# A change to a kernel

A Trainium2 kernel in raw Bass. Each change is traced through the code before it is run; then its result is given, and at the end why.

## The kernel

This version passes the check below. Parts that the changes do not touch are left out, as marked.

~~~python
from contextlib import ExitStack
import concourse.bass as bass
from concourse import mybir
ALU = mybir.AluOpType
ACT = mybir.ActivationFunctionType
AX = mybir.AxisListType
F32 = mybir.dt.float32
F16 = mybir.dt.float16
U32 = mybir.dt.uint32
P = 128
A_SCALE = 2.0 ** 12
R_SCALE = 2.0 ** 14
V_SCALE = 2.0 ** 10
EPS = 1e-5
HI, LO = 0, 1
def wait_apart(eng, sem, value):
    if not isinstance(value, int):
        value = eng.to_reg(value)
        eng.wait_ge(sem, 1)
    eng.wait_ge(sem, value)
class Steps:
    def __init__(self, eng, sem):
        self.eng, self.sem, self.base, self.n = eng, sem, 0, 0
    def done(self, ins):
        ins.then_inc(self.sem, 1)
# ... lines 26 to 28 left out
    def link(self, ins):
        self.done(ins)
        self.settle()
# ... lines 32 to 42 left out
def graph_layers(nc, xT, x, adj, adjT, tables, theta, w0T, b0, w2, b2, w3, xw_dram, r_dram, out):
    N, F = x.shape
    KB = N // P
    CW = 512
    CH = N // CW
    DIAG = CW // P
    TOP = 4
    UNIT = 4
    LISTED = UNIT * P
    LAG = 2
    GB = 4
    NG = KB // GB
    FAR = 4096.0
    with ExitStack() as ctx:
        def sb(name, shape, dt):
            return ctx.enter_context(nc.sbuf_tensor(name, shape, dt))
        def sem(name):
            return ctx.enter_context(nc.semaphore(name))
        at = sb("at", [P, 2, KB, N], F16)
        slots = sb("slots", [P, UNIT + 1, 2, N], F16)
        row = sb("row", [P, N], F32)
        g_bc = sb("g_bc", [P, N], F32)
        listed_f = sb("listed_f", [P, UNIT, P], F32)
        listed = sb("listed", [P, UNIT, 2, P], F16)
        xb = sb("xb", [P, KB, F], F32)
        x1 = sb("x1", [P, KB, F], F32)
        x1_pair = sb("x1_pair", [P, KB, 2, F], F16)
        node16 = sb("node16", [P, KB], F16)
        list_r = sb("list_r", [P, KB * KB], U32)
        list_at = sb("list_at", [P, KB * KB], U32)
        pick_r = sb("pick_r", [P, UNIT], U32)
        pick_at = sb("pick_at", [P, UNIT], U32)
        more_units = sb("more_units", [P, 1], U32)
        gathered = sb("gathered", [P, TOP, F], F32)
        y0 = sb("y0", [P, F], F32)
        ident = sb("ident", [P, P], F32)
        ident16 = sb("ident16", [P, P], F16)
        ones16 = sb("ones16", [P, P], F16)
        w2_s = sb("w2_s", [P, 2, 2 * F], F32)
        w3_s = sb("w3_s", [P, 2, F], F32)
        bias2 = sb("bias2", [P, F], F32)
# ... lines 84 to 95 left out
        d2 = sb("d2", [P, KB], F32)
        dinv2 = sb("dinv2", [P, KB], F32)
# ... lines 98 to 104 left out
        best = sb("best", [P, 8], F32)
        next_best = sb("next_best", [P, 8], F32)
        next_idx = sb("next_idx", [P, 8], U32)
        gather_idx = sb("gather_idx", [P, TOP], U32)
        stats = sb("stats", [P, GB, 6], F32)
        moments = sb("moments", [P, 2, GB, 2], F32)
        sd = sb("sd", [P, 2, GB], F32)
        rs = sb("rs", [P, 2, GB], F32)
        shift = sb("shift", [P, 2, GB], F32)
# ... lines 114 to 120 stand in the diff
        rows = [flat(slots[:, u]).bitcast(F32) for u in range(2)]
        nat = [slots[:, 2 + u] for u in range(2)]
        r_out = [slots[:, UNIT], row[:, :].bitcast(F16).rearrange("p (u n) -> p u n", u=2)]
        xT_s = g_bc[0:F, :]
        t0_diag, own_t = listed_f[:, 2, :], listed_f[:, 3, :]
# ... lines 126 to 133 stand in the diff
        tables_s = g_bc[:, 0:NT]
        tri_f, iota_f = tables_s[:, 0:P], tables_s[:, P:2 * P]
        base_f, node_f = tables_s[:, 2 * P:2 * P + KB * KB], tables_s[:, 2 * P + KB * KB:NT]
        lower_w, upper_w = 3 * HALF * P // 2, 3 * HALF * KB // 2
        lower = row[:, 0:lower_w].bitcast(F16).rearrange("p (h k c) -> p h k c", h=3, c=P)
        upper = row[:, lower_w:lower_w + upper_w].bitcast(F16).rearrange("p (h k c) -> p h k c", h=3, c=KB)
        at_tab = [NT]
        def tab(width):
            at_tab[0] += width
            return g_bc[:, at_tab[0] - width:at_tab[0]]
# ... lines 144 to 147 left out
        number_f = tab(KB * KB)
        assert at_tab[0] <= N
        place_f = listed_f[:, 0:2, :].rearrange("p b c -> p (b c)")
# ... lines 151 to 155 left out
        def carve_nodes():
            return carve(KB * F).rearrange("p (k f) -> p k f", f=F)
        x2, x3, x1_part = carve_nodes(), carve_nodes(), carve_nodes()
        u_top, u_bot, z_part = carve_nodes(), carve_nodes(), carve_nodes()
        pair2 = carve(KB * F).bitcast(F16).rearrange("p (k u f) -> p k u f", u=2, f=F)
        pair3 = carve(KB * F).bitcast(F16).rearrange("p (k u f) -> p k u f", u=2, f=F)
        ta = carve(GB * F).rearrange("p (k f) -> p k f", f=F)
        tb = carve(GB * F).rearrange("p (k f) -> p k f", f=F)
        x_t = [carve(GB * F) for _ in range(2)]
# ... lines 165 to 196 left out
        lists_ready = sem("lists_ready")
        r_loaded = [sem(f"r_loaded{b}") for b in range(UNIT)]
        listed_loaded = [sem(f"listed_loaded{b}") for b in range(UNIT)]
        listed_hi = sem("listed_hi")
        listed_ready = sem("listed_ready")
        slot_used = [sem(f"slot_used{b}") for b in range(UNIT - 1)]
# ... lines 203 to 206 left out
        row_used = sem("row_used")
        moments_ready = sem("moments_ready")
        sd_ready = sem("sd_ready")
        root_in = sem("root_in")
        root_out = sem("root_out")
        vec_ready = sem("vec_ready")
        mv_ready = sem("mv_ready")
        gdiag_ready = sem("gdiag_ready")
        gbank_ready = sem("gbank_ready")
        g_ready = sem("g_ready")
        idx_ready = sem("idx_ready")
        rows_gathered = sem("rows_gathered")
        x1_ready = sem("x1_ready")
        acc_ready = sem("acc_ready")
        x_ready = sem("x_ready")
        xt_ready = sem("xt_ready")
        xt_copied = sem("xt_copied")
        u_ready = sem("u_ready")
        u_evac = sem("u_evac")
# ... lines 226 to 232 left out
        def a_block(part, k, i):
            return at[:, part, k, bass.ts(i, P)]
# ... lines 235 to 239 left out
        def unit_count(eng):
            eng.wait_ge(units_ready, 1)
            return eng.value_load(more_units[0:1, 0:1], min_val=0, max_val=(KB - 1 + UNIT - 1) // UNIT - 1)
        block = ctx.enter_context(nc.Block())
        @block.sync
        def _(sp):
            sp.dma_start(rows[0], adj[0:P, :]).then_inc(rows_loaded[0], 16)
            sp.dma_start(th[:, :], theta.partition_broadcast(P)).then_inc(const_loaded, 16)
            sp.dma_start(rows[1], adj[P:2 * P, :]).then_inc(rows_loaded[1], 16)
# ... lines 249 to 252 left out
            def row_block(r, u, following=True):
                sp.wait_ge(r_ready, r + 1)
                if following:
                    sp.dma_start(rows[u], adj[bass.ds((r + 2) * P, P), :]).then_inc(rows_loaded[u], 16)
                sp.dma_start(r_dram[bass.ds(r * P, P), :], r_out[u].rearrange("p u n -> p (u n)")) \
# ... lines 258 to 261 left out
            sp.dma_start(xw_dram.rearrange("(k p) f -> p k f", p=P), xw_s).then_inc(xw_stored, 16)
# ... lines 263 to 265 left out
            for half in range(2):
                sp.dma_start(w2_s[half * F:half * F + F, half, :], w2).then_inc(const_loaded, 16)
                sp.dma_start(w3_s[half * F:half * F + F, half, :], w3).then_inc(const_loaded, 16)
# ... lines 269 to 275 left out
            own = slots[:, UNIT].rearrange("p u n -> p (u n)")
            sp.dma_start(own, r_dram[0:P, :]).then_inc(own_loaded, 16)
            with sp.Fori(1, KB) as i:
                sp.wait_ge(own_used, i)
                sp.dma_start(own, r_dram[bass.ds(i * P, P), :]).then_inc(own_loaded, 16)
# ... lines 281 to 287 left out
        def _(pool):
            nc.gpsimd.memset(ones16[:, :], 1.0).then_inc(pool_step, 1)
            pool.wait_ge(pool_step, 1)
            nc.gpsimd.affine_select(out=ident[:, :], in_=ones16[:, :], compare_op=ALU.is_equal, fill=0.0, base=0,
# ... lines 292 to 295 left out
            nc.gpsimd.memset(w3_s[:, :, :], 0.0).then_inc(w_zeroed, 1)
            pool.wait_ge(tables_loaded, 16)
            nc.gpsimd.tensor_copy(tri, tri_f).then_inc(tables_copied, 1)
            nc.gpsimd.tensor_copy(iota16, iota_f).then_inc(tables_copied, 1)
# ... lines 300 to 306 stand in the diff
                    if not first:
                        pool.wait_ge(listed_ready, v * UNIT + (b + 1 - UNIT))
                    nc.gpsimd.tensor_copy(pick_at[:, b:b + 1], list_at[:, bass.ds(slot0 + b, 1)]) \
                        .then_inc(pool_step, 1)
                    wait_apart(pool, pool_step, v * (2 * UNIT) + (2 * b + 3))
                    pool.indirect_dma_start(
# ... lines 313 to 318 stand in the diff
                        else:
                            pool.wait_ge(tile_ready, v * CH)
                    nc.gpsimd.tensor_copy(pick_r[:, b:b + 1], list_r[:, bass.ds(slot0 + b, 1)]) \
                        .then_inc(pool_step, 1)
                    wait_apart(pool, pool_step, v * (2 * UNIT) + (2 * b + 4))
                    pool.indirect_dma_start(
# ... lines 325 to 336 stand in the diff
            for u in range(2):
                pool.wait_ge(r_stored[u], 16 * KB // 2)
            pool.wait_ge(tp_ready[3], KB)
            gather_unit(0)
# ... lines 341 to 350 stand in the diff
            nc.scalar.activation(t01[:, :], th[:, :], ACT.Exp, scale=-1.0).then_inc(exp_done, 1)
            def row_block(r, u, turn):
                late = not (isinstance(r, int) and r < 2)
                act.wait_ge(rows_loaded[u], 16 * turn + 16)
                if late:
# ... lines 356 to 367 stand in the diff
                act.wait_ge(tp_ready[t], r + 1)
                half = t % 2 * KB // 2
                nc.scalar.copy(at[:, t // 2, half:half + KB // 2, bass.ds(r * P, P)],
                               banks[t][:, :].bitcast(F16).rearrange("p (k c) -> p k c", c=P)).then_inc(tp_evac[t], 1)
            row_block(0, 0, 0)
            row_block(1, 1, 0)
            for h in range(2):
                act.wait_ge(xw_ready, h + 1)
                nc.scalar.copy(xw_s[:, h * KB // 2:(h + 1) * KB // 2, :],
                               XW[h][:, :].rearrange("p (k f) -> p k f", f=F)).then_inc(xw_copied, 1)
# ... lines 378 to 380 left out
            act.wait_ge(root_in, 1)
            nc.scalar.activation(droot[:, :], u_s[:, :], ACT.Sqrt).then_inc(root_out, 1)
            more = unit_count(act)
            units, total = more + 1, more * KB + KB
            nc.scalar.copy(sd[:, 1, 0:1], eps_s[:, 0:1]).then_inc(tile_evac, CH)
# ... lines 386 to 391 stand in the diff
                    for k in range(HALF):
                        nc.scalar.activation(lower[:, n % 3, k, :], iota16, ACT.Square,
                                             bias=pos_f[:, n * HALF + k:n * HALF + k + 1]).then_inc(act_step, 1)
                    act_steps += HALF
# ... lines 396 to 407 stand in the diff
                        act.wait_ge(slot_used[b], v)
                    else:
                        act.wait_ge(tile_ready, v * CH)
                act.wait_ge(listed_loaded[b], v * 16 + 16)
                nc.scalar.activation(listed[:, b, HI, :], listed_f[:, b, :], ACT.Copy, scale=A_SCALE) \
                    .then_inc(listed_hi, 1)
            def evacuate_row(v):
                if not (isinstance(v, int) and v == 0):
                    act.wait_ge(row_used, v)
                for c in range(CH):
                    act.wait_ge(tile_ready, v * CH + (c + 1))
                    nc.scalar.copy(row[:, bass.ts(c, CW)], banks[c][:, :]).then_inc(tile_evac, 1)
            def unit(v, after_first=True):
                for b in range(UNIT - 1):
                    split_listed(v + 1, b)
                evacuate_row(v)
                split_listed(v + 1, UNIT - 1)
                if after_first:
                    deviation0(v - 1)
            def deviation0(v):
                act.wait_ge(moments_ready, v + 1)
                nc.scalar.activation(sd[:, 0, 0:1], moments[:, 0, 0, 1:2], ACT.Sqrt, bias=eps_s[:, 0:1]) \
# ... lines 430 to 435 stand in the diff
            deviation0(more * KB + (KB - 2))
            deviation0(more * KB + (KB - 1))
            roots = [2]
            def root(out_ap, in_ap, bias_ap=0.0):
                roots[0] += 1
                act.wait_ge(root_in, roots[0])
                nc.scalar.activation(out_ap, in_ap, ACT.Sqrt, bias=bias_ap).then_inc(root_out, 1)
            def deviation(n):
                root(sd[:, n % 2, :], moments[:, n % 2, :, 1], eps_s[:, 0:1])
            def turn_features(n):
                act.wait_ge(xt_ready, n + 1)
                nc.scalar.copy(x_t[n % 2], banks[2 * (n % 2)][:, 0:GB * F]).then_inc(xt_copied, 1)
            def evacuate_features(n, parts):
                act.wait_ge(u_ready, n + 1)
                g, width = n % NG, F * len(parts)
                u = banks[2 * (n % 2) + 1][:, 0:GB * width].rearrange("p (k f) -> p k f", f=width)
                for at_f, dst in parts:
                    nc.scalar.copy(dst[:, g * GB:g * GB + GB, :], u[:, :, at_f:at_f + F]).then_inc(u_evac, 1)
            deviation(0)
            for g in range(NG):
# ... lines 456 to 458 left out
                evacuate_features(g, [(F, u_bot), (0, u_top)])
# ... lines 460 to 466 left out
            def last_norm(g):
                act.wait_ge(shift_ready, g + 1)
                n = (2 * NG + g) % 2
                for b in range(GB // 2, GB):
                    ins = nc.scalar.activation(x4[:, g * GB + b, :], [ta, tb][n][:, b, :], ACT.Identity,
                                               bias=shift[:, n, b:b + 1], scale=rs[:, n, b:b + 1])
                ins.then_inc(out_act, 1)
# ... lines 474 to 479 left out
        def _(dve):
# ... lines 481 to 483 left out
            def row_block(r, u, turn):
                late = not (isinstance(r, int) and r < 2)
                dve.wait_ge(hi_ready, r + 1)
                scale = c_row[:, bass.ds(r, 1)]
                link(nc.vector.reciprocal(scale, d_scaled[:, bass.ds(r, 1)]))
                nc.vector.tensor_scalar(scale, scale, t1_scaled[:, 0:1], None, ALU.mult).then_inc(c_ready, 1)
                nc.vector.scalar_tensor_tensor(nat[u][:, LO, :], rows[u], A_SCALE, nat[u][:, HI, :],
                                               ALU.mult, ALU.subtract).then_inc(lo_ready, 1)
# ... lines 492 to 500 left out
                nc.vector.tensor_tensor(r_out[u][:, LO, own], own_t, r_out[u][:, HI, own],
                                        ALU.subtract).then_inc(r_ready, 1)
                dve.wait_ge(r_ready, r + 1)
            def evacuate(r, t):
                dve.wait_ge(tp_ready[t], r + 1)
                nc.vector.tensor_copy(at[:, t // 2, KB // 2:KB, bass.ds(r * P, P)],
                                      banks[t][:, :].bitcast(F16).rearrange("p (k c) -> p k c", c=P)) \
                    .then_inc(tp_evac[t], 1)
# ... lines 509 to 513 left out
            link(nc.vector.tensor_scalar(t1_scaled[:, :], t01[:, 1:2], A_SCALE * R_SCALE, None, ALU.mult))
# ... lines 515 to 524 left out
            def root(value):
                value.then_inc(root_in, 1)
                roots[0] += 1
            def wait_root():
                dve.wait_ge(root_out, roots[0])
            def split_vec():
                link(nc.vector.tensor_scalar(vec[:, :], vec[:, :], V_SCALE, None, ALU.mult))
                link(nc.vector.tensor_copy(vec16[:, :, HI], vec[:, :]))
                nc.vector.tensor_tensor(vec16[:, :, LO], vec[:, :], vec16[:, :, HI], ALU.subtract) \
                    .then_inc(vec_ready, 1)
            def matvec_out(n):
                dve.wait_ge(mv_ready, n + 1)
                link(nc.vector.tensor_copy(mv_s[:, :, :], VEC[:, 0:2 * KB].rearrange("p (k t) -> p k t", t=2)))
                link(nc.vector.tensor_tensor(vec[:, :], mv_s[:, :, 0], mv_s[:, :, 1], ALU.add))
                link(nc.vector.tensor_scalar(vec[:, :], vec[:, :], 1.0 / (A_SCALE * V_SCALE), None, ALU.mult))
            root(nc.vector.tensor_scalar(u_s[:, :], d_scaled[:, :], 1.0 / A_SCALE, None, ALU.mult))
            dve.wait_ge(root_in, 1)
            link(nc.vector.tensor_scalar(rdeg[:, :], u_s[:, :], 1.0, 1.0, ALU.add, ALU.max))
# ... lines 543 to 552 left out
            nc.vector.tensor_scalar(pos_f, flags16, -FAR, FAR, ALU.mult, ALU.add).then_inc(tables_ready, 1)
            dve.wait_ge(tables_ready, 1)
            dve.wait_ge(pos_ready, 1)
            link(nc.vector.tensor_tensor(pos_f, pos_f, POS[:, 0:KB * KB], ALU.add))
            link(nc.vector.tensor_reduce(u_s[:, :], COUNTS[:, 0:KB * KB].rearrange("p (r k) -> p r k", k=KB),
                                         AX.X, ALU.add))
            link(nc.vector.tensor_reduce(red[:, 0:1], u_s[:, :], AX.X, ALU.max))
            link(nc.vector.tensor_scalar(red[:, 1:2], red[:, 0:1], float(LISTED), None, ALU.is_gt))
            for n in range(2, (KB - 1 + UNIT - 1) // UNIT):
                link(nc.vector.tensor_scalar(red[:, 2:3], red[:, 0:1], float(LISTED * n), None, ALU.is_gt))
                link(nc.vector.tensor_tensor(red[:, 1:2], red[:, 1:2], red[:, 2:3], ALU.add))
            nc.vector.tensor_copy(more_units[:, :], red[:, 1:2]).then_inc(units_ready, 1)
            link(nc.vector.tensor_scalar(place_f, pos_f, 1.0 / P, -0.498, ALU.mult, ALU.add))
            link(nc.vector.tensor_scalar(place_f, place_f, 1.5 * 2.0 ** 23, None, ALU.add))
            link(nc.vector.tensor_scalar(place_f, place_f, -1.5 * 2.0 ** 23, None, ALU.add))
            link(nc.vector.scalar_tensor_tensor(lower16, place_f, -float(P), pos_f, ALU.mult, ALU.add))
# ... lines 569 to 579 stand in the diff
                if n >= 3:
                    dve.wait_ge(onehot_used, n - 2)
                link(nc.vector.tensor_tensor(upper[:, buf], iota16[:, 0:KB].unsqueeze(1).to_broadcast([P, HALF, KB]),
                                             upper16[:, cols].unsqueeze(2).to_broadcast([P, HALF, KB]),
                                             ALU.is_equal))
                ins = nc.vector.tensor_tensor(upper[:, buf], upper[:, buf],
                                              node16[:, h * HALF:h * HALF + HALF].unsqueeze(2)
                                              .to_broadcast([P, HALF, KB]), ALU.mult)
                if not by_act(n):
                    step.done(ins)
                    ins = nc.vector.tensor_tensor(lower[:, buf], iota16.unsqueeze(1).to_broadcast([P, HALF, P]),
                                                  lower16[:, cols].unsqueeze(2).to_broadcast([P, HALF, P]),
                                                  ALU.is_equal)
                ins.then_inc(onehot_dve, 1)
# ... lines 594 to 609 stand in the diff
            root(nc.vector.scalar_tensor_tensor(d2[:, :], vec[:, :], t01[:, 1:2], d2[:, :], ALU.mult, ALU.add))
            wait_root()
            link(nc.vector.reciprocal(dinv2[:, :], dinv2[:, :]))
            link(nc.vector.tensor_tensor(g_col[:, :], dinv[:, :], dinv2[:, :], ALU.mult))
            step.done(nc.vector.tensor_scalar(g_out[:, :], g_col[:, :], 1.0 / (A_SCALE * R_SCALE), None, ALU.mult))
            link(nc.vector.scalar_tensor_tensor(q_col[:, :], dinv2[:, :], A_SCALE * R_SCALE, droot[:, :],
                                                ALU.mult, ALU.mult))
# ... lines 617 to 622 stand in the diff
                    ins = nc.vector.tensor_tensor(g_diag[:, q, part],
# ... lines 624 to 635 stand in the diff
                step.settle_apart()
                for b in range(len(h)):
                    ins = nc.vector.bn_aggr(moments[:, n, b, :], stats[:, b, :])
                    if b < len(h) - 1:
                        step.done(ins)
# ... lines 641 to 650 stand in the diff
                link(nc.vector.tensor_tensor(row[:, :], row[:, :], g_bc[:, :], ALU.mult))
                own = bass.ds(i * P, P)
                step.done(nc.vector.scalar_tensor_tensor(row[:, own], ident[:, :], q_col[:, bass.ds(i, 1)], row[:, own],
                                                    ALU.mult, ALU.add))
            def select(v):
                step.link_apart(nc.vector.max(next_best[:, :], row[:, :]))
                nc.vector.max_index(next_idx[:, :], next_best[:, :], row[:, :]).then_inc(row_used, 1)
            def hand_over(v):
# ... lines 659 to 671 stand in the diff
                dve.wait_ge(sd_ready, v + 1)
                link(nc.vector.reciprocal(rs[:, 0, 0:1], sd[:, 0, 0:1]))
                link(nc.vector.tensor_scalar(x1[:, bass.ds(i, 1), :].squeeze(1), h0, moments[:, 0, 0, 0:1],
                                             rs[:, 0, 0:1], ALU.subtract, ALU.mult))
                link(nc.vector.tensor_scalar(x1_pair[:, bass.ds(i, 1), HI, :].squeeze(1),
                                             x1[:, bass.ds(i, 1), :].squeeze(1), V_SCALE, None, ALU.mult))
                nc.vector.scalar_tensor_tensor(x1_pair[:, bass.ds(i, 1), LO, :].squeeze(1),
                                               x1[:, bass.ds(i, 1), :].squeeze(1), V_SCALE,
                                               x1_pair[:, bass.ds(i, 1), HI, :].squeeze(1),
                                               ALU.mult, ALU.subtract).then_inc(x1_ready, 1)
            def unit(v, after_first=True):
                for b in range(UNIT - 1):
                    split_listed(v + 1, b)
                scale_row(v)
                split_listed(v + 1, UNIT - 1)
                step.settle_apart()
                select(v)
# ... lines 689 to 703 stand in the diff
                                                  ALU.mult))
            step.settle()
            own = bass.ts(KB - 1, P)
            step.done(nc.vector.scalar_tensor_tensor(row[:, own], ident[:, :], q_col[:, KB - 1:KB], row[:, own],
# ... lines 708 to 715 stand in the diff
            link(nc.vector.tensor_scalar(x1_part, x1[:, :, :], 0.9, 1.0, ALU.mult, ALU.add))
            def group(t, g):
                return t[:, g * GB:g * GB + GB, :]
            def spread(col):
                return col.unsqueeze(2).to_broadcast([P, GB, F])
# ... lines 721 to 724 left out
            def norm_group(dst, h, signal, count):
# ... lines 726 to 728 left out
                for b in range(GB):
                    ins = nc.vector.tensor_scalar(dst[:, b, :], h[:, b, :], moments[:, n, b, 0:1], rs[:, n, b:b + 1],
                                                  ALU.subtract, ALU.mult)
                    if b < GB - 1:
                        step.done(ins)
                ins.then_inc(signal, 1)
                dve.wait_ge(signal, count)
            unscale = 1.0 / (A_SCALE * V_SCALE)
            def acc(layer, g):
                dve.wait_ge(acc_ready, 2 * layer + g // (NG // 2) + 1)
                return banks[[4, 6, 4][layer] + g * GB * F // 512][:, (g * GB * F) % 512:(g * GB * F) % 512 + GB * F] \
                    .rearrange("p (k f) -> p k f", f=F)
            def feature_pair(n, pair, evacuations):
                g = n % NG
                dve.wait_ge(u_evac, evacuations)
                link(nc.vector.tensor_scalar(group(pair[:, :, HI, :], g), group(u_bot, g), V_SCALE, None, ALU.mult))
                nc.vector.scalar_tensor_tensor(group(pair[:, :, LO, :], g), group(u_bot, g), V_SCALE,
                                               group(pair[:, :, HI, :], g), ALU.mult, ALU.subtract) \
                    .then_inc(pair_ready, 1)
            for g in range(NG):
                link(nc.vector.scalar_tensor_tensor(ta, acc(0, g), unscale, group(x1, g), ALU.mult, ALU.mult))
                link(nc.vector.tensor_reduce(red[:, :], ta, AX.X, ALU.add))
                link(nc.vector.scalar_tensor_tensor(ta, spread(red[:, :]), -0.01, group(x1_part, g),
                                                    ALU.mult, ALU.add))
# ... lines 753 to 759 left out
            for g in range(NG):
                step.done(nc.vector.tensor_tensor(group(z_part, g), group(u_bot, g),
                                                  spread(rdeg[:, g * GB:g * GB + GB]), ALU.mult))
                link(nc.vector.tensor_tensor(group(u_top, g), group(u_top, g),
                                             bias2[:, :].unsqueeze(1).to_broadcast([P, GB, F]), ALU.add))
                link(nc.vector.tensor_tensor(group(z_part, g), group(z_part, g), group(u_top, g), ALU.add))
            dve.wait_ge(pair_ready, NG)
            link(nc.vector.tensor_scalar(rdeg[:, :], rdeg[:, :], unscale, None, ALU.mult))
            for g in range(NG):
                link(nc.vector.tensor_tensor(ta, acc(1, g), spread(rdeg[:, g * GB:g * GB + GB]), ALU.mult))
                link(nc.vector.tensor_tensor(ta, ta, group(z_part, g), ALU.add))
# ... lines 771 to 782 left out
            def last_norm(g):
                n = (2 * NG + g) % 2
                dve.wait_ge(root_out, roots[0] - (g + 1 < NG))
# ... lines 786 to 788 left out
                for b in range(GB // 2):
                    ins = nc.vector.tensor_scalar(x4[:, g * GB + b, :], [ta, tb][n][:, b, :], moments[:, n, b, 0:1],
# ... lines 791 to 793 left out
                ins.then_inc(out_dve, 1)
            for g in range(NG):
# ... lines 796 to 799 left out
                link(nc.vector.scalar_tensor_tensor(h, acc(2, g), unscale, group(x3, g), ALU.mult, ALU.add))
# ... lines 801 to 805 left out
        def _(pe):
            def features0():
                pe.wait_ge(xw_in_loaded, 32)
                for k in range(KB):
                    ins = nc.tensor.matmul(XW[k // (KB // 2)][:, bass.ts(k % (KB // 2), F)], xT_s[:, bass.ts(k, P)],
                                           w0_s, start=True, stop=True)
                    if k % (KB // 2) == KB // 2 - 1:
                        ins.then_inc(xw_ready, 1)
# ... lines 814 to 817 left out
            def row_block(r, u):
                for t in range(4):
# ... lines 820 to 824 left out
                    for k in range(KB // 2):
                        ins = nc.tensor.transpose(banks[t][:, :].bitcast(F16)[:, bass.ts(k, P)],
                                                  nat[u][:, part, bass.ts(h * KB // 2 + k, P)], ident16[:, :])
                    ins.then_inc(tp_ready[t], 1)
                    if t == 1:
                        for k in range(KB):
                            nc.tensor.matmul(FLAGS[:, bass.ds(r * KB + k, 1)], nat[u][:, HI, bass.ts(k, P)],
                                             ones16[:, 0:1], start=True, stop=True, skip_group_check=True)
# ... lines 833 to 841 left out
            def positions():
# ... lines 843 to 846 left out
                for s in range(1, KB):
                    nc.tensor.matmul(pos[:, :, s:KB], ones16[:, :], flags[:, :, 0:KB - s], start=False,
                                     stop=(s == KB - 1), skip_group_check=True)
                nc.tensor.matmul(COUNTS[:, 0:KB * KB], ones16[:, :], flags16, start=True, stop=True) \
                    .then_inc(pos_ready, 1)
            def list_step(n):
                r, h = n // 2, n % 2
                buf = n % 3
                pe.wait_ge(onehot_dve, n + 1)
# ... lines 856 to 862 stand in the diff
            def matvec(n):
                pe.wait_ge(vec_ready, n + 1)
                for i in range(KB):
                    for k in range(KB):
                        nc.tensor.matmul(VEC[:, 2 * i:2 * i + 2], a_block(HI, k, i), vec16[:, k, :],
# ... lines 868 to 889 stand in the diff
                              start, stop, skip=True)
            more = unit_count(pe)
            units, total = more + 1, more * KB + KB
            def row_of_products(i):
                pe.wait_ge(own_loaded, 16 * i + 16)
                for c in range(CH):
# ... lines 896 to 904 stand in the diff
                        pe.wait_ge(r_loaded[b], v * 16 + 16)
                        pe.wait_ge(listed_ready, v * UNIT + (b + 1))
                        for c in range(CH):
                            if b == 0:
                                pe.wait_ge(tile_evac, v * CH + (c + 1))
                            ins = block_products(listed[:, b, HI, :], listed[:, b, LO, :], b, c, False,
                                                 b == UNIT - 1)
                            if b == UNIT - 1:
                                ins.then_inc(tile_ready, 1)
                        if b < UNIT - 1:
                            ins.then_inc(slot_used[b], 1)
            def aggregate(first_bank, pair, ks):
                per = 512 // F
# ... lines 918 to 921 left out
                for i, k in order:
                    ins = triple(banks[first_bank + i // per][:, bass.ts(i % per, F)], a_block(HI, k, i),
                                 a_block(LO, k, i), pair[:, k, HI, :], pair[:, k, LO, :],
                                 k == 0 and i % per == 0, k == KB - 1, skip=True)
                    if k == KB - 1 and i % per == per - 1:
                        ins.then_inc(acc_ready, 1)
# ... lines 928 to 933 stand in the diff
            def project(n, w, width):
                g = n % NG
                src = [x2, x3][n // NG]
                pe.wait_ge(x_ready, n + 1)
                if n >= 2:
                    pe.wait_ge(u_evac, 2 * (n - 1) if n <= NG + 1 else NG + n - 1)
                for b in range(0, GB, 2):
                    ins = nc.tensor.transpose(banks[2 * (n % 2)][:, bass.ts(b // 2, P)],
                                              src[:, g * GB + b:g * GB + b + 2, :].rearrange("p k f -> p (k f)"),
                                              ident[:, :])
                ins.then_inc(xt_ready, 1)
                pe.wait_ge(xt_copied, n + 1)
                for b in range(GB // 2):
                    ins = nc.tensor.matmul(banks[2 * (n % 2) + 1][:, bass.ts(b, 2 * width)],
                                           x_t[n % 2][:, bass.ts(b, P)], w[:, :, :].rearrange("p b f -> p (b f)"),
                                           start=True, stop=True)
                ins.then_inc(u_ready, 1)
            pe.wait_ge(const_loaded, 96)
            for layer, (w, width, pair, first_bank) in enumerate([(w2_s, 2 * F, pair2, 6), (w3_s, F, pair3, 4)]):
# ... lines 953 to 959 left out
def kernel(x, adj, L0_gnn_theta, L0_gnn_W, L0_gnn_b, L1_gnn_t, L2_gnn_W, L2_gnn_b, L3_gnn_weight):
# ... lines 961 to 974 left out
    ], axis=1).astype(np.float32)
    arrays = {
# ... lines 977 to 984 left out
        "w2": np.ascontiguousarray(np.concatenate([w2[:f], w2[f:]], axis=1)),
# ... lines 986 to 997 left out
~~~

## The check

Each version is built for the chip and then run in the instruction-level simulator with its race detector on. The run must end, and the outputs must be finite and agree with the reference within bounds. A version can fail by a data race, a semaphore race, a deadlock, NaN or inf, wrong values, a read of memory that it has not written, or a refusal by the build. The simulator fills memory that was never written with NaN and refuses most reads of bytes that still belong to an earlier tile.

## Change 1, to the kernel above

~~~diff
--- before.py
+++ after.py
@@ -114,7 +114,9 @@
         red = sb("red", [P, GB], F32)
         banks = [ctx.enter_context(nc.psum_tensor(f"bank{i}", [P, 512], F32)) for i in range(8)]
         FLAGS, COUNTS, VEC, POS = banks[5], banks[4], banks[6], banks[7]
-        LISTS = banks[5]
+        LISTS = [banks[5], banks[4]]
+        G_BANKS = banks[4:8]
+        EARLY = 10
         XW = [banks[6], banks[7]]
         def flat(t):
             return t.rearrange("p u n -> p (u n)")
@@ -126,8 +128,8 @@
         tri, iota16 = listed[:, 0, HI, :], listed[:, 0, LO, :]
         w0_s = x1_pair[0:F, 0:2, :, :].rearrange("p a b f -> p (a b f)")[:, 0:2 * F].bitcast(F32)
         bias0 = gathered[:, 1, :]
-        h0 = gathered[:, 0, :]
         xw_s = x1[:, :, :]
+        gathered_last = g_bc[:, 0:TOP * F].rearrange("p (s f) -> p s f", f=F)
         g_diag = row[:, :].bitcast(F16).rearrange("p (q u k c) -> p q u k c", q=CH, u=2, c=P)
         HALF = KB // 2
         NT = P + P + KB * KB + KB
@@ -300,7 +302,7 @@
             nc.gpsimd.tensor_copy(node16[:, :], node_f).then_inc(tables_copied, 1)
             more = unit_count(pool)
             units, total = more + 1, more * KB + KB
-            def gather_unit(v):
+            def gather_unit(v, before_last=None):
                 first = isinstance(v, int) and v == 0
                 slot0 = row_block_of(v, units) * KB + (v % units) * UNIT
                 for b in range(UNIT):
@@ -313,6 +315,8 @@
                         out=listed_f[:, b, :], out_offset=None, in_=adjT,
                         in_offset=bass.IndirectOffsetOnAxis(ap=pick_at[:, b:b + 1], axis=0),
                     ).then_inc(listed_loaded[b], 16)
+                    if b == UNIT - 1 and before_last is not None:
+                        gather_best(before_last)
                     if not first:
                         if b < UNIT - 1:
                             pool.wait_ge(slot_used[b], v)
@@ -325,12 +329,16 @@
                         out=slots[:, b].rearrange("p u n -> p (u n)"), out_offset=None, in_=r_dram,
                         in_offset=bass.IndirectOffsetOnAxis(ap=pick_r[:, b:b + 1], axis=0),
                     ).then_inc(r_loaded[b], 16)
-            def gather_best(v):
-                wait_apart(pool, idx_ready, v + 1)
+            def gather_best(v, last=False):
+                if last:
+                    wait_apart(pool, row_used, v + 1)
+                else:
+                    wait_apart(pool, idx_ready, v + 1)
+                into, idx = (gathered_last, next_idx) if last else (gathered[:, :, :], gather_idx)
                 for s in range(TOP):
                     pool.indirect_dma_start(
-                        out=gathered[:, s, :], out_offset=None, in_=xw_dram,
-                        in_offset=bass.IndirectOffsetOnAxis(ap=gather_idx[:, s:s + 1], axis=0),
+                        out=into[:, s, :], out_offset=None, in_=xw_dram,
+                        in_offset=bass.IndirectOffsetOnAxis(ap=idx[:, s:s + 1], axis=0),
                     ).then_inc(rows_gathered, 16)
             pool.wait_ge(lists_ready, 1)
             pool.wait_ge(xw_stored, 16)
@@ -341,10 +349,9 @@
             pool.wait_ge(lists_ready, 2)
             gather_unit(1)
             with pool.Fori(2, total) as v:
-                gather_unit(v)
-                gather_best(v - 2)
+                gather_unit(v, before_last=v - 2)
             gather_best(more * KB + (KB - 2))
-            gather_best(more * KB + (KB - 1))
+            gather_best(more * KB + (KB - 1), last=True)
         @block.scalar
         def _(act):
             act.wait_ge(const_loaded, 16)
@@ -356,12 +363,12 @@
                     act.wait_ge(tp_ready[3], r - 1)
                 nc.scalar.activation(nat[u][:, HI, :], rows[u], ACT.Copy, scale=A_SCALE,
                                      accum_out=d_scaled[:, bass.ds(r, 1)]).then_inc(hi_ready, 1)
-                evacuate(r, 0)
                 act.wait_ge(c_ready, r + 1)
                 if late:
                     act.wait_ge(r_stored[u], 16 * turn)
                 nc.scalar.activation(r_out[u][:, HI, :], rows[u], ACT.Copy, scale=c_row[:, bass.ds(r, 1)]) \
                     .then_inc(rhi_ready, 1)
+                evacuate(r, 0)
                 evacuate(r, 2)
                 evacuate(r, 3)
             def evacuate(r, t):
@@ -386,6 +393,9 @@
             act.wait_ge(places_ready, 1)
             act_steps = 0
             for n in range(2 * KB):
+                if n == KB + EARLY:
+                    act.wait_ge(root_in, 2)
+                    nc.scalar.activation(dinv2[:, :], d2[:, :], ACT.Sqrt).then_inc(root_out, 1)
                 if by_act(n):
                     if n >= 3:
                         act.wait_ge(onehot_used, n - 2)
@@ -396,12 +406,6 @@
                     act.wait_ge(act_step, act_steps)
                     nc.scalar.activation(lower[:, n % 3], lower[:, n % 3], ACT.Relu, bias=one_s[:, 0:1], scale=-1.0) \
                         .then_inc(onehot_act, 1)
-            act.wait_ge(root_in, 2)
-            nc.scalar.activation(dinv2[:, :], d2[:, :], ACT.Sqrt).then_inc(root_out, 1)
-            act.wait_ge(lists_ready, 2)
-            for q in range(CH):
-                act.wait_ge(gbank_ready, q + 1)
-                nc.scalar.mul(g_bc[:, bass.ts(q, CW)], VEC[:, :], 1.0 / V_SCALE).then_inc(g_ready, 1)
             def split_listed(v, b):
                 if not (isinstance(v, int) and v == 0):
                     if b < UNIT - 1:
@@ -430,6 +434,10 @@
                     .then_inc(sd_ready, 1)
             for b in range(UNIT):
                 split_listed(0, b)
+            act.wait_ge(lists_ready, 2)
+            for q in range(CH):
+                act.wait_ge(gbank_ready, q + 1)
+                nc.scalar.mul(g_bc[:, bass.ts(q, CW)], G_BANKS[q][:, :], 1.0 / V_SCALE).then_inc(g_ready, 1)
             unit(0, after_first=False)
             with act.Fori(1, more * KB + (KB - 1)) as v:
                 unit(v)
@@ -569,11 +577,12 @@
             def evacuate_lists(half):
                 dve.wait_ge(onehot_used, KB * (half + 1))
                 cols = slice(half * KB * HALF, (half + 1) * KB * HALF)
-                link(nc.vector.tensor_scalar(number_f[:, cols], LISTS[:, cols], 0.0, node_f[:, 0:1],
+                lists = LISTS[half][:, 0:KB * HALF]
+                link(nc.vector.tensor_scalar(number_f[:, cols], lists, 0.0, node_f[:, 0:1],
                                              ALU.is_equal, ALU.mult))
-                link(nc.vector.tensor_tensor(number_f[:, cols], number_f[:, cols], LISTS[:, cols], ALU.add))
+                link(nc.vector.tensor_tensor(number_f[:, cols], number_f[:, cols], lists, ALU.add))
                 link(nc.vector.tensor_scalar(list_r[:, cols], number_f[:, cols], -1.0, None, ALU.add))
-                nc.vector.tensor_tensor(list_at[:, cols], LISTS[:, cols], base_f[:, cols], ALU.add) \
+                nc.vector.tensor_tensor(list_at[:, cols], lists, base_f[:, cols], ALU.add) \
                     .then_inc(lists_ready, 1)
             def onehots(n):
                 h, buf, cols = n % 2, n % 3, slice(n * HALF, n * HALF + HALF)
@@ -594,16 +603,16 @@
             dve.wait_ge(r_stored[1], 16 * KB // 2)
             link(nc.vector.tensor_copy(upper16, place_f))
             nc.vector.tensor_scalar(pos_f, lower16, -1.0, None, ALU.mult).then_inc(places_ready, 1)
-            for n in range(KB):
+            for n in range(EARLY):
                 onehots(n)
-            evacuate_lists(0)
             matvec_out(0)
             link(nc.vector.tensor_tensor(u_s[:, :], vec[:, :], dinv[:, :], ALU.mult))
             link(nc.vector.tensor_tensor(vec[:, :], u_s[:, :], dinv[:, :], ALU.mult))
             split_vec()
-            for n in range(KB, 2 * KB):
+            for n in range(EARLY, KB + EARLY):
                 onehots(n)
-            evacuate_lists(1)
+                if n == KB + 2:
+                    evacuate_lists(0)
             matvec_out(1)
             link(nc.vector.tensor_tensor(vec[:, :], vec[:, :], dinv[:, :], ALU.mult))
             link(nc.vector.tensor_scalar(d2[:, :], u_s[:, :], t01[:, 0:1], 1.0, ALU.mult, ALU.add))
@@ -617,6 +626,9 @@
             link(nc.vector.tensor_scalar(vec[:, :], g_col[:, :], V_SCALE, None, ALU.mult))
             link(nc.vector.tensor_copy(g_hi[:, :], vec[:, :]))
             link(nc.vector.tensor_tensor(u_s[:, :], vec[:, :], g_hi[:, :], ALU.subtract))
+            for n in range(KB + EARLY, 2 * KB):
+                onehots(n)
+            evacuate_lists(1)
             def spread_g(q):
                 blocks = slice(q * DIAG, q * DIAG + DIAG)
                 for part, g in ((HI, vec), (LO, u_s)):
@@ -624,12 +636,17 @@
                                                   ident[:, :].unsqueeze(1).to_broadcast([P, DIAG, P]),
                                                   g[:, blocks].unsqueeze(2).to_broadcast([P, DIAG, P]), ALU.mult)
                     ins.then_inc(gdiag_ready, 1)
-            spread_g(0)
+            def split_listed(v, b):
+                dve.wait_ge(listed_hi, v * UNIT + (b + 1))
+                nc.vector.scalar_tensor_tensor(listed[:, b, LO, :], listed_f[:, b, :], A_SCALE, listed[:, b, HI, :],
+                                               ALU.mult, ALU.subtract).then_inc(listed_ready, 1)
+            for b in range(UNIT):
+                split_listed(0, b)
+            for q in range(CH):
+                spread_g(q)
             dve.wait_ge(xb_loaded, 32)
             link(nc.vector.tensor_tensor(xb[:, :, :], xb[:, :, :],
                                          bias0.unsqueeze(1).to_broadcast([P, KB, F]), ALU.add))
-            for q in range(1, CH):
-                spread_g(q)
             def measure(n, h):
                 for b in range(len(h)):
                     step.done(nc.vector.bn_stats(stats[:, b, :], h[b]))
@@ -641,10 +658,6 @@
                 return ins
             more = unit_count(dve)
             units, total = more + 1, more * KB + KB
-            def split_listed(v, b):
-                dve.wait_ge(listed_hi, v * UNIT + (b + 1))
-                nc.vector.scalar_tensor_tensor(listed[:, b, LO, :], listed_f[:, b, :], A_SCALE, listed[:, b, HI, :],
-                                               ALU.mult, ALU.subtract).then_inc(listed_ready, 1)
             def scale_row(v):
                 i = row_block_of(v, units)
                 dve.wait_ge(tile_evac, v * CH + 2 * CH)
@@ -659,13 +672,14 @@
                 dve.wait_ge(row_used, v + 1)
                 step.done(nc.vector.tensor_copy(best[:, :], next_best[:, :]))
                 nc.vector.tensor_copy(gather_idx[:, :], next_idx[:, 0:TOP]).then_inc(idx_ready, 1)
-            def finish(v):
+            def finish(v, rows=gathered[:, :, :], weights=best):
                 i = row_block_of(v, units)
+                h0 = rows[:, 0, :]
                 dve.wait_ge(rows_gathered, v * 64 + 64)
                 step.settle()
-                link(nc.vector.tensor_tensor(gathered[:, :, :], gathered[:, :, :],
-                                             best[:, 0:TOP].unsqueeze(2).to_broadcast([P, TOP, F]), ALU.mult))
-                link(nc.vector.tensor_reduce(y0[:, :], gathered[:, :, :].rearrange("p s f -> p f s"), AX.X, ALU.add))
+                link(nc.vector.tensor_tensor(rows, rows, weights[:, 0:TOP].unsqueeze(2).to_broadcast([P, TOP, F]),
+                                             ALU.mult))
+                link(nc.vector.tensor_reduce(y0[:, :], rows.rearrange("p s f -> p f s"), AX.X, ALU.add))
                 link(nc.vector.scalar_tensor_tensor(h0, y0[:, :], g_out[:, bass.ds(i, 1)],
                                                     xb[:, bass.ds(i, 1), :].squeeze(1), ALU.mult, ALU.add))
                 measure(0, [h0]).then_inc(moments_ready, 1)
@@ -689,15 +703,12 @@
                 if after_first:
                     finish(v - 1)
                 hand_over(v)
-            for b in range(UNIT):
-                split_listed(0, b)
             dve.wait_ge(g_ready, CH)
             unit(0, after_first=False)
             with dve.Fori(1, more * KB + (KB - 1)) as v:
                 step.enter(v - 1, 11)
                 unit(v)
                 step.leave(more * KB + (KB - 2))
-            finish(more * KB + (KB - 2))
             for c in range(CH):
                 dve.wait_ge(tile_ready, total * CH - (CH - 1 - c))
                 step.done(nc.vector.tensor_tensor(row[:, bass.ts(c, CW)], banks[c][:, :], g_bc[:, bass.ts(c, CW)],
@@ -708,8 +719,8 @@
                                                      ALU.mult, ALU.add))
             step.settle_apart()
             select(total - 1)
-            hand_over(total - 1)
-            finish(more * KB + (KB - 1))
+            finish(more * KB + (KB - 2))
+            finish(more * KB + (KB - 1), gathered_last, next_best)
             step = Steps(dve, late_step)
             link = step.link
             dve.wait_ge(x1_ready, total)
@@ -856,7 +867,7 @@
                 if by_act(n):
                     pe.wait_ge(onehot_act, n // 3 + 1)
                 for k in range(HALF):
-                    ins = nc.tensor.matmul(LISTS[:, r * KB:r * KB + KB], lower[:, buf, k, :], upper[:, buf, k, :],
+                    ins = nc.tensor.matmul(LISTS[r // HALF][:, bass.ts(r % HALF, KB)], lower[:, buf, k, :], upper[:, buf, k, :],
                                            start=(h == 0 and k == 0), stop=(h == 1 and k == HALF - 1),
                                            skip_group_check=True)
                 ins.then_inc(onehot_used, 1)
@@ -868,22 +879,23 @@
                                          start=(k == 0), stop=False, skip_group_check=True)
                         nc.tensor.matmul(VEC[:, 2 * i:2 * i + 1], a_block(LO, k, i), vec16[:, k, HI:HI + 1],
                                          start=False, stop=(k == KB - 1), skip_group_check=True)
-                    list_step(n * KB + i)
+                    if n == 1 or i >= KB - EARLY:
+                        list_step(n * KB + i - (KB - EARLY))
                 nc.tensor.matmul(VEC[:, 2 * KB:2 * KB + 1], ident16[:, :], ident16[:, 0:1],
                                  start=True, stop=True).then_inc(mv_ready, 1)
             def spread_g(q):
                 pe.wait_ge(gdiag_ready, 2 * q + 2)
-                if q:
-                    pe.wait_ge(g_ready, q)
-                nc.tensor.matmul(VEC[:, :], ones16[:, :], g_diag[:, q, HI].rearrange("p k c -> p (k c)"),
+                nc.tensor.matmul(G_BANKS[q][:, :], ones16[:, :], g_diag[:, q, HI].rearrange("p k c -> p (k c)"),
                                  start=True, stop=False)
-                nc.tensor.matmul(VEC[:, :], ones16[:, :], g_diag[:, q, LO].rearrange("p k c -> p (k c)"),
+                nc.tensor.matmul(G_BANKS[q][:, :], ones16[:, :], g_diag[:, q, LO].rearrange("p k c -> p (k c)"),
                                  start=False, stop=True).then_inc(gbank_ready, 1)
             for t in range(4):
                 pe.wait_ge(tp_evac[t], KB)
             positions()
             matvec(0)
             matvec(1)
+            for n in range(KB + EARLY, 2 * KB):
+                list_step(n)
             def block_products(lhs_hi, lhs_lo, slot, c, start, stop):
                 cols = bass.ts(c, CW)
                 return triple(banks[c][:, :], lhs_hi, lhs_lo, slots[:, slot, HI, cols], slots[:, slot, LO, cols],
@@ -896,9 +908,6 @@
                     pe.wait_ge(tile_evac, units * (i * CH) + (c + 1))
                     ins = block_products(a_block(HI, i, i), a_block(LO, i, i), UNIT, c, True, False)
                 ins.then_inc(own_used, 1)
-                if i == 0:
-                    for q in range(CH):
-                        spread_g(q)
                 with pe.Fori(0, units) as g:
                     v = units * i + g
                     for b in range(UNIT):
@@ -928,6 +937,9 @@
             for i in range(KB + LAG):
                 if i < KB:
                     row_of_products(i)
+                if i == 0:
+                    for q in range(CH):
+                        spread_g(q)
                 if i >= LAG:
                     pe.wait_ge(x1_ready, units * (i - LAG + 1))
                     aggregate(4, x1_pair, [i - LAG])
~~~

### Trace

1. Hunks in order.
 - Names: `LISTS = [banks[5], banks[4]]`, `G_BANKS = banks[4:8]`, `EARLY = 10`.
 - `h0` becomes local; `gathered_last` is the first TOP*F columns of `g_bc`.
 - Pool: `gather_best` runs inside `gather_unit` at b = 3. The last one waits `row_used`, indexes by `next_idx` and writes `gathered_last`; `rows_gathered` still counts it.
 - ACT: `evacuate(r, 0)` moves after the r_out copy, the second Sqrt moves to n = KB+EARLY, and the `g_bc` copies move after `split_listed(0, b)`.
 - DVE: onehots are regrouped, `evacuate_lists` moves, `split_listed(0, b)` comes earlier, all `spread_g` now stand before the `xb` add, `finish` gets arguments, and the tail is reordered.
 - PE: list_step is renumbered, `spread_g` uses four banks and follows row 0.

2. Sizes. `g_diag` splits row's 2N halves into CH*2*DIAG*P, and `banks[c]` with `banks[4:8]` fits CH = 4, so N = 2048, KB = 16, HALF = 8. SBUF gains no allocation.

3. List numbering. In matvec(0), i = 6..15 gives `n * KB + i - 6` = 0..9. In matvec(1), i = 0..15 gives 10..25. The added loop does 26..31. DVE makes 0..9, 10..25, 26..31. Each step is covered once and in the same order. Steps 0..15 have r = 0..7 and go to bank 5 columns 0..127; 16..31 go to bank 4. `evacuate_lists(0)` waits `onehot_used` 16 and `evacuate_lists(1)` waits 32, so the read slices match. Each r's `start` clears bits, not data, in the bank (the Trainium skill's PSUM page), so finished columns survive.

4. Can bank 4 be written while COUNTS is read? list_step(16) waits `onehot_dve` 17, which DVE reaches only after the linked `tensor_reduce` of COUNTS. Bank 5 is not written after step 15, so reading it at DVE n = 18 meets PE in bank 4 or 6. No conflict.

5. Does the early Sqrt deadlock? ACT finishes its share of n ≤ 25, then waits `root_in` 2. DVE gives that after `matvec_out(1)`, which needs PE steps through 25. Those need ACT only for n ≤ 25. DVE then waits `root_out` 2, makes 26..31, and ACT resumes. It closes. `vec` and `u_s` are untouched by the printed onehots and `evacuate_lists`, so spread_g still reads g.

6. ACT row_block: the r_out copy waits `c_ready` r+1. DVE prints that after `hi_ready` and the reciprocal, before any transpose evacuation. `r_stored[u]` at 16*turn concerns row r-2. Delaying `evacuate(r, 0)` only holds PE's next use of bank 0. Lines 492 to 500 are left out; nothing printed makes a cycle.

7. Aliases of the earlier split. DVE's write of `listed[:, 0, LO]` destroys `iota16`, but it follows `evacuate_lists(1)`, hence `onehot_used` 32, hence all ACT and DVE readers. ACT's write of `listed[:, 0, HI]` destroys `tri`, whose use in positions precedes. The places of lower16 and upper16 are in left-out lines, among the `tab` definitions. `g_bc` is still overwritten only after `lists_ready` 2, when the table readers are done.

8. g spread. `g_diag` overlays lower/upper in row; DVE writes it after `onehot_used` 32. Banks 4 and 5 were read by then, bank 6 by matvec_out(1), and bank 7 (POS) earlier; PE waits `gdiag_ready` 2q+2. ACT reads each bank after `gbank_ready` q+1. aggregate writes bank 4 only after `x1_ready`, which follows DVE's `g_ready` 4. ACT's `evacuate_row(0)` overwrites row after all four copies, so PE has read `g_diag`. Ordered.

9. Is PE's late spread_g a cycle? With units = 1, row 0 needs `tile_evac` 1..4 (ACT's initial CH), listed_ready 1..4 and r_loaded; none needs g. With units = 2, v = 1 needs `tile_evac` 5, given by `evacuate_row(0)` after ACT's wait on `gbank_ready`, and PE produces that only after the loop. So units > 1 would hang. units is 1 unless a row block lists more than LISTED = 512 columns. The inputs are not printed; listing pays only for a sparse adjacency, so units = 1 is likely. This fault is conditional.

10. Pool loop. At v = 2, b = 3: the listed_f gather is issued, then `gather_best(0)` waits `idx_ready` 1, then `tile_ready` 8 follows. hand_over(0) precedes unit 1's work, so the wait is met. finish(0) runs in unit(1), after split_listed(2, 3), whose listed gather was issued just before gather_best(0). At a middle v the pattern is the same. Inside the loop `hand_over(v)` follows `finish(v - 1)`, so gathers for v start only after the wait for v-1 has passed: one set of rows_gathered increments is outstanding at a time. The finish body still makes the same number of links, so `step.enter(v - 1, 11)` holds.

11. Tail data, total = 16. hand_over(14) leaves `best` and `gather_idx` for row 14. The new tail scales row 15, then `select(15)` fills next_best and next_idx and raises `row_used` to 16. finish(14) reads `gathered` and `best`; finish(15) reads `gathered_last` and `next_best`. `g_bc` was last read by the row scaling, settled before select, so Pool's write to it after `row_used` 16 is ordered. Operands, shapes and index columns fit. PE's wait for x1_ready 15 comes after row 15's products, so nothing cycles; ACT's deviation0(14), deviation0(15) match DVE's order.

12. Tail counting. Can finish(14)'s wait be met by the wrong increments? Pool issues four DMAs for v = 14, each `.then_inc(rows_gathered, 16)`, reaching 15*64 = 960 when complete. It then waits only `row_used` 16 and issues four more on the same semaphore. DVE reaches `dve.wait_ge(rows_gathered, v * 64 + 64)`, i.e. 960, only after issuing `select(15)`. So the second set may already be running while the first is unfinished: 896 plus a mixture of both sets reaches 960.

13. Does anything order the two sets? `row_used` comes from max_index and depends on no completion of the row-14 gather. `idx_ready` 15 only started it. DVE's waits between hand_over(14) and select(15) are `tile_ready` and its own steps. The removed order, finish(14) before `hand_over(15)`, was the link that kept the last gather from starting. Could one Pool queue supply it? The Trainium skill's DMA page says two DMAs in flight on one semaphore can satisfy a wait with the later one's early engine completions, and that a queue does not order DMAs. It does not. If the wait passes early, the multiply of `gathered` also races with row 14's gather.

14. Weighing. Lists, banks, g and aliases close. The units > 1 hang depends on data that probably do not occur. The shared `rows_gathered` at the tail is present at any unit count: the wait for 960 can be met by increments of either of two unordered sets. Forecast: the race detector reports a semaphore race there; a pass remains possible only if it takes one queue's DMA completions as ordered.

Verdict before the run: it fails with a semaphore race (chance of passing: 23 in 100).

### Result

The version failed with a semaphore race.

~~~text
SemaphoreRace: Pool (I-490) increments semaphore 168:rows_gathered from 960 to 976 and is not ordered after DVE (I-1573)'s wait for it >= 960, which can be met by Pool (I-474) (incremented it to 912), Pool (I-477) (incremented it to 928), Pool (I-480) (incremented it to 944), Pool (I-483) (incremented it to 960) and also by Pool (I-477) (incremented it to 928), Pool (I-480) (incremented it to 944), Pool (I-483) (incremented it to 960) and this update: on hardware the wait may pass after either.
~~~

## Trying a fix

Steps 12 and 13 name this fault: DVE I-1573's wait for `rows_gathered` 960 races with Pool I-490's increment from 960 to 976, the last set's first. A separate semaphore for the last set cures it and keeps the two gathers overlapped.

~~~diff
--- before.py
+++ after.py
@@ -219,4 +219,5 @@
         idx_ready = sem("idx_ready")
         rows_gathered = sem("rows_gathered")
+        last_gathered = sem("last_gathered")
         x1_ready = sem("x1_ready")
         acc_ready = sem("acc_ready")
@@ -336,9 +337,10 @@
                     wait_apart(pool, idx_ready, v + 1)
                 into, idx = (gathered_last, next_idx) if last else (gathered[:, :, :], gather_idx)
+                landed = last_gathered if last else rows_gathered
                 for s in range(TOP):
                     pool.indirect_dma_start(
                         out=into[:, s, :], out_offset=None, in_=xw_dram,
                         in_offset=bass.IndirectOffsetOnAxis(ap=idx[:, s:s + 1], axis=0),
-                    ).then_inc(rows_gathered, 16)
+                    ).then_inc(landed, 16)
             pool.wait_ge(lists_ready, 1)
             pool.wait_ge(xw_stored, 16)
@@ -673,8 +675,11 @@
                 step.done(nc.vector.tensor_copy(best[:, :], next_best[:, :]))
                 nc.vector.tensor_copy(gather_idx[:, :], next_idx[:, 0:TOP]).then_inc(idx_ready, 1)
-            def finish(v, rows=gathered[:, :, :], weights=best):
+            def finish(v, rows=gathered[:, :, :], weights=best, last=False):
                 i = row_block_of(v, units)
                 h0 = rows[:, 0, :]
-                dve.wait_ge(rows_gathered, v * 64 + 64)
+                if last:
+                    dve.wait_ge(last_gathered, TOP * 16)
+                else:
+                    dve.wait_ge(rows_gathered, v * 64 + 64)
                 step.settle()
                 link(nc.vector.tensor_tensor(rows, rows, weights[:, 0:TOP].unsqueeze(2).to_broadcast([P, TOP, F]),
@@ -721,5 +726,5 @@
             select(total - 1)
             finish(more * KB + (KB - 2))
-            finish(more * KB + (KB - 1), gathered_last, next_best)
+            finish(more * KB + (KB - 1), gathered_last, next_best, last=True)
             step = Steps(dve, late_step)
             link = step.link
~~~

`rows_gathered` now ends at 960, so only the four row-14 gathers can complete that wait. The last four raise `last_gathered` to 64, and `finish` for row 15 waits for exactly that. The patch takes one more semaphore; the number 168 in the message suggests room. The main risk is a fault in the tail or the later layers that the race hid, since their left-out lines were likely not reached. The printed aliases and counts there agree, so a pass is expected. Chance of passing: 87 in 100.

The patched version passed the check.

The pass confirms that with a semaphore of its own for the last set the race is gone and the tail and later layers, which the try had to leave open, also agree; the patched version was not run on a chip. The patch cures the fault, adds no order and keeps the two sets overlapped, at the price of one semaphore. The cycle of step 9 for `units` above 1 is another place to mend.

## Why change 1 failed

A wait for at least a count is safe from an increment it did not count when that increment is ordered after the wait, or after the increments that the wait counted; the last set here had neither order. The rule is a settled point of semaphore waits.

Before the change, `finish(more * KB + (KB - 2))` came before `hand_over(total - 1)`, whose `idx_ready` released the last gather, so its increments were ordered after the wait. On a chip the failing version could multiply rows that had not yet landed (not run).

The trace in hindsight. The forecast of a failure was right. Step 12 decided it, and step 13 showed that nothing remaining orders the two sets.

Step 10 holds for the loop, as it says; for v = 15 the gather starts on `row_used` 16, possibly before the wait for 960 has passed, and step 12 treats that tail.

Step 9 rests on a guess, "units = 1 is likely". The wait for 960 = 15 * 64 means that v = 14 at the first `finish` of the tail, so `more` = 0 and units = 1 in this run. The cycle it describes for more units is in code that the patch leaves alone, so the patched version has it too (not run). Steps 6 and 7 lean on left-out lines.

To carry over. When a tail is reordered so that a second group of DMAs is ordered neither after the wait on the first group nor after the first group's increments, check whether both groups raise the same semaphore; if they do, the first wait's count can be filled by the second.
